# A change to a kernel

A Trainium2 kernel in raw Bass. Each change is traced through the code before it is run; then its result is given, and at the end why.

## The inputs

From the reference program:

~~~python
kernel_name = 'mk_flamingo_gated_d2_seqx_r8_3b70f5'
~~~

The reference program's inputs, by name, type and shape:

~~~text
x: float32 [32, 128, 128]
ctx_1024: float32 [32, 128, 128]
g_xattn: float32 [2]
g_ffn: float32 [2]
L0_xattn_ifgate_w: float32 [16, 384]
L0_xattn_ifgate_b: float32 [16]
L0_xattn_outnorm_w: float32 [128]
L0_ffn_W1: float32 [512, 128]
L0_ffn_b1: float32 [512]
L0_ffn_W2: float32 [128, 512]
L0_ffn_b2: float32 [128]
L1_ffn_gate_weight: float32 [8, 128]
L1_ffn_w1: float32 [8, 512, 128]
L1_ffn_b1: float32 [8, 512]
L1_ffn_w2: float32 [8, 128, 512]
L1_ffn_b2: float32 [8, 128]
~~~

## The kernel

This version passes the check below. Parts that the changes do not touch are left out, as marked.

~~~python
# ... lines 1 to 3 stand in the diff
F32 = mybir.dt.float32
BF16 = mybir.dt.bfloat16
I16 = mybir.dt.int16
I32 = mybir.dt.int32
U32 = mybir.dt.uint32
ALU = mybir.AluOpType
ACT = mybir.ActivationFunctionType
AX = mybir.AxisListType.X
P = 128
B = 32
D = 128
NH, DH = 8, 16
# ... lines 16 to 20 left out
KTH = 4 * 128 * 6
MAGIC = 12582912.0
BIG = 1e30
# ... lines 24 to 47 stand in the diff
NS = 2
def program(nc, x, ctx_, g_x, g_f, if_w, if_b, on_w, a_w1, a_b1, a_w2, a_b2, gate_w, m_w1, m_b1, m_w2, m_b2, out):
    with ExitStack() as stack:
        def sb(name, shape, dt=F32):
            return stack.enter_context(nc.sbuf_tensor(name, shape, dt))
        def sem(name):
            return stack.enter_context(nc.semaphore(name))
# ... lines 55 to 58 left out
        A = sb("A", [P, 16384])
        Bm = sb("Bm", [P, 14848])
        slab = sb("slab", [P, 2048])
        slab2 = sb("slab2", [P, 512])
        PS = stack.enter_context(nc.psum_tensor("PS", [P, 8, 512], F32))
# ... lines 64 to 78 left out
        mblk = Bm[:, 10752:12800].bitcast(BF16).rearrange("p (g h t) -> p g h t", g=G4, h=4)
        osq = A[:, 12288:13312].rearrange("p (n c) -> p n c", n=2)
        hid = A[:, 0:16384].rearrange("p (c t) -> p c t", c=NC)
        hq = Bm[:, 0:8192].bitcast(BF16).rearrange("p (c t) -> p c t", c=NC)
        xq = Bm[:, 8192:10240].bitcast(BF16)
        xqT = Bm[:, 10240:12288].bitcast(BF16)
        hqi = Bm[:, 0:8192].bitcast(I16).rearrange("p (c t) -> p c t", c=NC)
# ... lines 86 to 103 stand in the diff
        x4l = A[:, 6144:8192].bitcast(BF16)
        x4f = A[:, 8192:9216].rearrange("p (s t) -> p s t", s=2)
        hf = A[:, 9216:13312].rearrange("p (s c t) -> p s c t", s=2, c=NC)
        hh = A[:, 9216:13312].bitcast(BF16).rearrange("p (s c t w) -> p s c t w", s=2, c=NC, w=2)[:, :, :, :, 1]
        hl = A[:, 13312:15360].bitcast(BF16).rearrange("p (s c t) -> p s c t", s=2, c=NC)
# ... lines 109 to 111 left out
        w2l = kT_w2[:, 2048:4096].bitcast(BF16).rearrange("p (e c t) -> p e c t", e=E, c=NC)
        identf = sb("identf", [P, P])
        identb = sb("identb", [P, P], BF16)
# ... lines 115 to 121 stand in the diff
        pidx = sb("pidx", [P, 8], I32)
        hidx = sb("hidx", [P, 8], I32)
        hidf = sb("hidf", [P, 8])
        pm = sb("pm", [P, 16])
# ... lines 126 to 132 stand in the diff
        ifb_b = sb("ifb_b", [P, 16])
        onw_b = sb("onw_b", [P, D])
        tgr = sb("tgr", [P, 4])
        tg = sb("tg", [P, 4])
        ab1_n = Bm[0:NC, 9088:9216]
        ab2_b = sb("ab2_b", [P, D])
        gw_n = Bm[0:E, 9216:9344]
# ... lines 140 to 154 left out
        w2n = xn_w1[:, 512:1024]
        wtmp = xn_w1[:, 1024:2048]
        wqb = xn_w1[:, 3584:4096].bitcast(BF16)
# ... lines 158 to 165 stand in the diff
        eT = sb("eT", [P, 2, B])
        ec = sb("ec", [P, B])
        aa_tmp = Bm[:, 10752:14848].rearrange("p (b d) -> p b d", b=B)
        wraw = slab[:, 0:2048].rearrange("p (s c) -> p s c", s=4)
        lg = A[:, 15360:15616].rearrange("p (b e) -> p b e", b=B)
        gts = A[:, 15616:15872].rearrange("p (b e) -> p b e", b=B)
        gtT = A[0:32, 15872:16128].rearrange("p (s t) -> p s t", s=2)
# ... lines 173 to 178 left out
        S = {n: sem(n) for n in (
# ... lines 180 to 185 left out
            "gain_ready", "norm_step", "onto_step", "osq_done", "osum_done", "root_step", "roots_ready", "weighted", "x2_ready",
            "mm_ready", "mm_turned", "mm_global", "mm_spread", "scale_ready", "x_scaled", "xq_first", "xq_ready",
# ... lines 188 to 194 stand in the diff
            "gt_turned", "gt_kept", "gb_done", "gb_added", "h_ready", "h_gelu", "h_low_pool", "h_low_dve", "y_ready",
            "y_added", "stored")}
# ... lines 197 to 203 stand in the diff
            return PS[:, n, 0:256].bitcast(BF16)
        def g4(ap, g):
# ... lines 206 to 208 left out
        def rep(ap, n):
            return ap.unsqueeze(1).to_broadcast([ap.shape[0], n, ap.shape[1]])
# ... lines 211 to 220 left out
        def raw_load(sp, n):
            if n >= 4:
                sp.wait_ge(S["raw_turned"], n - 3)
            if n < E:
                dst, src = four(wraw[:, n % 4, :]), m_w1[n].rearrange("(c p) d -> p c d", c=NC)
            else:
                dst, src = wraw[:, n % 4, :], m_w2[n - E]
# ... lines 228 to 294 stand in the diff
            small = [(ifw_n, if_w), (ifb_b[:], if_b.partition_broadcast(P)),
                     (onw_b[:], on_w.partition_broadcast(P)),
# ... lines 297 to 299 left out
            for c in range(4):
                sp.dma_start(xs[:, 8 * c:8 * c + 8], x[8 * c:8 * c + 8].rearrange("b t d -> t b d")).then_inc(x_in[c], 16)
                sp.dma_start(cs[:, 8 * c:8 * c + 8], ctx_[8 * c:8 * c + 8].rearrange("b t d -> t b d")).then_inc(ctx_in[c], 16)
                if c == 0:
                    for dst, src in small:
                        sp.dma_start(dst, src).then_inc(S["small_in"], 16)
            sp.wait_ge(S["consts_made"], 1)
            for k in range(4):
                sp.dma_start(b2blk[8 * k:8 * k + 8, k, :], m_b2).then_inc(S["b2_in"], 16)
            sp.wait_ge(S["q_turned"], 2)
            sp.dma_start(w1n.rearrange("p (c d) -> p c d", c=NC), a_w1.rearrange("(c p) d -> p c d", c=NC)).then_inc(S["aw_in"], 16)
            sp.dma_start(w2n, a_w2).then_inc(S["aw_in"], 16)
# ... lines 312 to 322 stand in the diff
                sp.wait_ge(S["bias_added"], k + 1)
                sp.dma_start(out[4 * blk:4 * blk + 4].rearrange("b t d -> t b d"), g4(xs, blk)).then_inc(S["stored"], 16)
            for blk in range(3 * NS, G4):
                sp.wait_ge(S["y_added"], blk * E + (E + 2))
                sp.dma_start(out[4 * blk:4 * blk + 4].rearrange("b t d -> t b d"), g4(xs, blk)).then_inc(S["stored"], 16)
            sp.wait_ge(S["stored"], 16 * G4)
        @block.gpsimd
        def _(pool):
            steps = [0]
            def link(ins):
                steps[0] += 1
                ins.then_inc(S["pool_step"], 1)
                pool.wait_ge(S["pool_step"], steps[0])
            pool.memset(identf[:], 0.0)
            pool.memset(identb[:], 0.0)
            pool.memset(tri[:], 1.0)
            pool.memset(neg[:], 0.0)
            pool.memset(ones[:], 1.0)
# ... lines 341 to 347 stand in the diff
            pool.affine_select(out=identb[:], in_=identb[:], compare_op=ALU.not_equal, fill=1.0, base=0, pattern=line, channel_multiplier=-1)
            pool.affine_select(out=tri[:], in_=tri[:], compare_op=ALU.is_ge, fill=0.0, base=0, pattern=line, channel_multiplier=-1)
            pool.affine_select(out=neg[:], in_=neg[:], compare_op=ALU.is_ge, fill=-BIG, base=0, pattern=line, channel_multiplier=-1).then_inc(S["consts_made"], 1)
# ... lines 351 to 376 left out
            def onto(m):
                pool.tensor_tensor(g4(xs, m), g4(xs, m), four(osq[:, m % 2]), ALU.add).then_inc(S["x2_ready"], 1)
# ... lines 379 to 390 left out
            pool.wait_ge(S["ln_done"], G4 + 4)
            pool.wait_ge(S["ln_half"], 1)
# ... lines 393 to 407 stand in the diff
                pool.tensor_tensor(x4l[:, w], x4f[:, g % 2, :], x4h[:, w], ALU.subtract).then_inc(S["x4_split"], 1)
            def low(blk, e, c):
                pool.wait_ge(S["h_gelu"], blk * (E * NC) + (e * NC + c + 5))
                pool.tensor_tensor(hl[:, e % 2, c, :], hf[:, e % 2, c, :], hh[:, e % 2, c, :], ALU.subtract).then_inc(S["h_low_pool"], 1)
# ... lines 412 to 416 left out
        def _(act):
            steps = [0]
            def link(ins):
                steps[0] += 1
                ins.then_inc(S["act_step"], 1)
                act.wait_ge(S["act_step"], steps[0])
            def ln(n, halves=(0, 1)):
                for h in halves:
                    act.wait_ge(S["bn_done"], 2 * n + h + 1)
                    if n == 1 and h == 0:
                        w = slice(16 * h, 16 * h + 16)
                        link(act.activation(lnt[:, 5, w], lnt[:, 4, w], ACT.Ln, bias=cst[:, 0:1]))
                        act.activation(lnt[:, 7, w], lnt[:, 5, w], ACT.Exp, scale=-0.5).then_inc(S["ln_sqrt"], 1)
                        continue
                    act.activation(lnt[:, 5, 16 * h:16 * h + 16], lnt[:, 4, 16 * h:16 * h + 16], ACT.Sqrt, bias=cst[:, 0:1]).then_inc(S["ln_sqrt"], 1)
# ... lines 432 to 434 left out
            for g in range(G4):
                act.wait_ge(S["c_turned"], g + 1)
                act.activation(kT[:, 512 * g:512 * g + 512], bank(2 + g % 2), ACT.Copy).then_inc(S["k_kept"], 1)
                if g in (3, 4):
                    ln(0, (g - 3,))
            for g in range(G4):
# ... lines 441 to 444 left out
                act.activation(qT2[:, g % 2], bank(g % 2), ACT.Copy).then_inc(S["q_kept"], 1)
# ... lines 446 to 448 left out
            act.activation(pre, pre, ACT.Tanh, scale=1.0 / GATE_CAP).then_inc(S["gates_capped"], 1)
            act.wait_ge(S["gates_capped"], 1)
            link(act.activation(nlf, pre[:, :, NH:2 * NH], ACT.Exp, scale=-GATE_CAP))
            act.activation(nlf, nlf, ACT.Ln, bias=cst[:, 3:4]).then_inc(S["nlf_ready"], 1)
            fl = lambda v, w: v[:, w].rearrange("p g t -> p (g t)")
            for r in range(2):
                for w in range(2):
# ... lines 456 to 459 left out
                    act.activation(fl(av_cut, w), fl(av_res if r else av, w), ACT.Copy).then_inc(S["cut_done"], 1)
            act.wait_ge(S["left_over"], 3)
            act.activation(fl(av_part, 0), fl(av_res, 0), ACT.Identity, scale=pm[:, 4:5]).then_inc(S["part_ready"], 1)
            act.preload_act_table_set("natural_log_exp_and_others")
            act.wait_ge(S["m_tok_ready"], 1)
            act.activation(expnm[:], expnm[:], ACT.Exp).then_inc(S["expnm_ready"], 1)
            act.wait_ge(S["scale_ready"], 1)
            act.activation(wtmp[:, 0:HID], w1n, ACT.Identity, scale=qs[:, 2:3], bias=cst[:, 2:3])
            act.activation(wtmp[:, HID:2 * HID], w2n, ACT.Identity, scale=qs[:, 3:4], bias=cst[:, 2:3]).then_inc(S["w_scaled"], 1)
            def weights_exp(b, half):
# ... lines 470 to 472 left out
                act.activation(decay[b % 2][:, half, :], bank(half), ACT.Exp).then_inc(S["exp_done"], 1)
            def keep_turned(b):
# ... lines 475 to 477 left out
                act.activation(ot[:, b % 2].rearrange("p m t -> p (m t)"), bank(6, 0, 2 * P), ACT.Copy).then_inc(S["ot_kept"], 1)
            def keep(b):
# ... lines 480 to 482 left out
                own = bank(7, 0, 2 * P).rearrange("p (j w) -> p j w", j=NH)[:, :, 0:VW]
                act.activation(oall[:, b % 16, :].rearrange("p (j w) -> p j w", j=NH), own, ACT.Copy).then_inc(S["o_kept"], 1)
# ... lines 485 to 489 left out
            def roots(m):
# ... lines 491 to 496 left out
                act.wait_ge(S["root_step"], m + 1)
                act.activation(f(0), f(2), ACT.Exp, scale=-0.5).then_inc(S["roots_ready"], 1)
# ... lines 499 to 504 stand in the diff
                    ln(1, (0,))
                if b >= 1:
# ... lines 507 to 523 left out
            for n in range(2):
                act.wait_ge(S["wq_turned"], n + 1)
                dst = w1q if n == 0 else w2q.rearrange("p c d -> p (c d)")
                act.activation(dst, bankb(5 + n), ACT.Copy).then_inc(S["wq_kept"], 1)
            act.activation(gwarm, cst[:, 0:1], ACT.Gelu)
            def scale_x(c):
# ... lines 530 to 532 left out
                act.activation(xqi[:, w], xn_w1[:, w], ACT.Copy, scale=qs[:, 8:9]).then_inc(S["x_scaled"], 1)
# ... lines 534 to 536 left out
            for nb in range(G4):
                act.wait_ge(S["xq_turned"], nb + 1)
                act.activation(xqT[:, 512 * nb:512 * nb + 512], bankb(nb % 2), ACT.Copy).then_inc(S["xqT_kept"], 1)
                for c in range(NC):
                    act.wait_ge(S["ffn1_done"], NC * nb + c + 1)
                    act.activation(hid[:, c, 512 * nb:512 * nb + 512], bank(2 + c), ACT.Gelu, scale=qs[:, 12:13],
                                   bias=small_t[:, 80 + c:81 + c]).then_inc(S["gelu_done"], 1)
# ... lines 544 to 546 left out
            for nb in range(G4):
                w = slice(512 * nb, 512 * nb + 512)
                act.activation(hqi[:, :, w], hid[:, :, w], ACT.Copy, scale=qs[:, 16:17]).then_inc(S["h_scaled"], 1)
            ln(2, (0,))
            for g in range(G4):
# ... lines 552 to 556 left out
                act.activation(xT2[:, g % 2, :], bank(g % 2), ACT.Copy, scale=-2.0)
                act.activation(xTsq[:, g % 2, :], bank(g % 2), ACT.Square).then_inc(S["x3T_kept"], 1)
            for n in range(TURNS):
                j0, j1 = JB * n, min(JB * n + JB, QC)
                act.wait_ge(S["d_turned"], n + 1)
                own = bank(4 + n % 4, 0, NSTEP * (j1 - j0)).rearrange("p (j s) -> p j s", s=NSTEP)
                act.activation(dd[:, :, j0:j1].rearrange("p s j -> p j s"), own, ACT.Sqrt).then_inc(S["dist_kept"], 1)
# ... lines 564 to 588 stand in the diff
            def rest(n):
                act.wait_ge(S["w_left"], n + 1)
                act.activation(weights(n)[1][:, n % E], four(bank(4 + n % 4)), ACT.Copy).then_inc(S["w_split"], 1)
# ... lines 592 to 596 left out
            act.wait_ge(S["e_kept"], 1)
# ... lines 598 to 602 left out
            for g in range(G4):
# ... lines 604 to 610 left out
                act.activation(x4h[:, 512 * g:512 * g + 512], bank(6 + g % 2), ACT.Copy).then_inc(S["x4_kept"], 1)
            def gelu(blk, e):
                act.wait_ge(S["y_ready"], blk * E + (e + 1))
                for c in range(NC):
                    act.wait_ge(S["h_ready"], blk * (E * NC) + (e * NC + c + 1))
                    b1 = small_t[:, 48 + e * NC + c:49 + e * NC + c]
                    act.activation(hf[:, e % 2, c, :], bank(c), ACT.Gelu_apprx_tanh, bias=b1).then_inc(S["h_gelu"], 1)
            def keep_y(blk, e):
                act.wait_ge(S["y_ready"], blk * E + (e + 3))
                act.activation(ykept[:, bass.ds(blk * (512 * E) + e * 512, 512)], bank(4 + e % 2), ACT.Copy).then_inc(S["y_added"], 1)
# ... lines 621 to 627 left out
            for e in range(1, E + 2):
                if e < E:
                    gelu(NS, e)
                if e - 1 < G4:
                    act.wait_ge(S["gt_turned"], e)
                    act.activation(gtT[:, (e - 1) % 2, :], PS[0:32, 6, 0:P], ACT.Copy).then_inc(S["gt_kept"], 1)
                if e >= 2:
                    act.wait_ge(S["gb_done"], e - 1)
                    act.activation(gbias[:, 512 * (e - 2):512 * (e - 1)], bank(7), ACT.Copy).then_inc(S["gb_kept"], 1)
# ... lines 637 to 640 left out
        def _(dve):
            steps = [0]
            def link(ins):
                steps[0] += 1
                ins.then_inc(S["dve_step"], 1)
                dve.wait_ge(S["dve_step"], steps[0])
            def ts(out, a, s1, s2, op0, op1=ALU.bypass):
                return dve.tensor_scalar(out, a, s1, s2, op0, op1)
            def ln_stats(n, h):
# ... lines 650 to 657 left out
                dve.scalar_tensor_tensor(out=t(4), in0=t(2), scalar=1.0 / D, in1=t(6), op0=ALU.mult, op1=ALU.add).then_inc(S["bn_done"], 1)
# ... lines 659 to 685 left out
            def spread(n):
                dve.wait_ge(S["mm_turned"], n + 1)
                link(dve.tensor_reduce(gq[0:2, 0:1], PS[0:2, 7, 0:P], AX, ALU.max))
                ts(gq[0:2, 2:4], identf[0:2, 0:2], gq[0:2, 0:1], None, ALU.mult).then_inc(S["mm_global"], 1)
                dve.wait_ge(S["mm_spread"], n + 1)
                link(dve.tensor_copy(mm[:, 2:4], bank(7, P, P + 2)))
            def affine(o):
# ... lines 693 to 696 left out
                link(ts(q(2), q(0), mm[:, 3:4], MAGIC, ALU.mult, ALU.add))
                link(ts(q(2), q(2), MAGIC, -128.0, ALU.subtract, ALU.add))
                link(ts(q(2), q(2), -128.0, 127.0, ALU.max, ALU.min))
                ts(q(3), q(2), -1.0, 127.0, ALU.mult, ALU.add)
                link(ts(q(2), q(2), -1.0, -128.0, ALU.mult, ALU.add))
            dve.sem_inc(S["y_added"], 2)
# ... lines 703 to 714 stand in the diff
            ts(pm[:, 3:4], pidx[:, 1:2], 2.0, -1.0, ALU.is_ge, ALU.mult)
            ts(pm[:, 4:5], pidx[:, 1:2], 3.0, None, ALU.is_lt)
# ... lines 717 to 725 stand in the diff
                ts(selb[:, k, :], ones[:], pm[:, 6 + k:7 + k], None, ALU.mult)
                ins = ts(bmask[:, k], last(hpos[:, 0:4], P), pm[:, 6 + k:7 + k], None, ALU.mult)
# ... lines 728 to 733 left out
            for h in range(2):
# ... lines 735 to 739 left out
                if h == 0:
                    dve.wait_ge(S["small_turned"], 1)
                    link(dve.tensor_copy(small_t[:, 0:92], bank(6, 0, 92)))
                    dve.tensor_tensor(wkv[:], small_t[:, 16:32], small_t[:, 32:48], ALU.add).then_inc(S["small_kept"], 1)
# ... lines 744 to 756 left out
            dve.tensor_reduce(mm[:, 0:2], wtmp.rearrange("p (w c) -> p w c", w=2), AX, ALU.max).then_inc(S["mm_ready"], 1)
# ... lines 758 to 762 left out
            dve.tensor_tensor(pre, bank(4).rearrange("p (b w) -> p b w", b=B), pre, ALU.add).then_inc(S["gates_biased"], 1)
            spread(0)
            link(ts(qs[:, 0:2], mm[:, 2:4], 1.0 / 127.0, 1e-8, ALU.mult, ALU.max))
            dve.reciprocal(qs[:, 2:4], qs[:, 0:2]).then_inc(S["scale_ready"], 1)
# ... lines 767 to 783 left out
            def left_over(w, r, src):
                dve.wait_ge(S["cut_done"], 2 * r + w + 1)
                dve.scalar_tensor_tensor(out=fl(av_res, w), in0=fl(av_cut, w), scalar=pm[:, 2 + r:3 + r], in1=fl(src, w),
                                         op0=ALU.mult, op1=ALU.add).then_inc(S["left_over"], 1)
# ... lines 788 to 804 left out
            def weights_of(b, half):
# ... lines 806 to 809 left out
                dve.tensor_tensor(smat[:, b % 2, half, :].rearrange("p (j c) -> p j c", j=2),
                                  decay[b % 2][:, half, :].rearrange("p (j c) -> p j c", j=2),
                                  PS[:, 2 + 2 * half:4 + 2 * half, 0:256], ALU.mult).then_inc(S["prod_done"], 1)
# ... lines 813 to 821 left out
            def mean_squares(m):
# ... lines 823 to 825 left out
                dve.scalar_tensor_tensor(out=f(1), in0=f(1), scalar=1.0 / DH, in1=f(2), op0=ALU.mult, op1=ALU.add).then_inc(S["osum_done"], 1)
# ... lines 827 to 841 left out
            ts(expnm[:], expnm[:], 4.0, 4 * BACKEND_EPS, ALU.mult, ALU.add).then_inc(S["gain_ready"], 1)
            dve.wait_ge(S["gain_ready"], 1)
            for b in range(B):
# ... lines 845 to 851 left out
                if b == 0:
                    ts(wqb, wtmp, MAGIC, None, ALU.subtract).then_inc(S["wq_ready"], 1)
# ... lines 854 to 870 left out
            def late_norm(m):
# ... lines 872 to 877 left out
                dve.tensor_tensor(g4(xs, m), g4(xs, m), four(t), ALU.add).then_inc(S["x2_ready"], 1)
# ... lines 879 to 895 left out
            dve.tensor_reduce(mm[:, 0:2], hmm[:], AX, ALU.max).then_inc(S["mm_ready"], 1)
# ... lines 897 to 934 left out
            def add2(nb):
                dve.wait_ge(S["ffn2_done"], nb + 1)
                dve.scalar_tensor_tensor(out=g4(xs, nb), in0=four(bank(nb % 2)), scalar=qs[:, 13:14], in1=g4(xs, nb),
                                         op0=ALU.mult, op1=ALU.add).then_inc(S["ffn2_added"], 1)
# ... lines 939 to 966 left out
            for g in range(G4):
                dve.wait_ge(S["dsum_done"], g + 1)
# ... lines 969 to 1006 stand in the diff
                    ins = ts(path[:, b, :], pathm[:, b, :], eT[:, 1, b:b + 1], None, ALU.is_le)
                ins.then_inc(S["path_ready"], 1)
            def add_expanded(g):
                dve.wait_ge(S["expanded"], g + 1)
                dve.scalar_tensor_tensor(out=g4(xs, g), in0=four(bank(1 + g % 2)), scalar=tg[:, 1:2], in1=g4(xs, g),
                                         op0=ALU.mult, op1=ALU.add).then_inc(S["expanded_added"], 1)
# ... lines 1013 to 1069 left out
            def low_parts(blk, e):
                for c in range(NC):
                    dve.wait_ge(S["h_gelu"], blk * (E * NC) + (e * NC + c + 5))
                    dve.tensor_tensor(hl[:, e % 2, c, :], hf[:, e % 2, c, :], hh[:, e % 2, c, :], ALU.subtract).then_inc(S["h_low_dve"], 1)
# ... lines 1074 to 1082 left out
            def late_sum(j, e):
                for k in range(4):
# ... lines 1085 to 1089 left out
                    dve.scalar_tensor_tensor(out=row, in0=kept, scalar=gate, in1=row,
                                             op0=ALU.mult, op1=ALU.add).then_inc(S["late_added"], 1)
            def bias_sum(blk):
                rows = slice(512 * blk, 512 * blk + 512) if isinstance(blk, int) else bass.ds(blk * 512, 512)
                row = xs[:].rearrange("p b d -> p (b d)")[:, rows]
                dve.tensor_tensor(row, row, gbias[:, rows], ALU.add).then_inc(S["bias_added"], 1)
# ... lines 1096 to 1126 left out
        def _(pe):
# ... lines 1128 to 1130 left out
            def spread(n):
                pe.wait_ge(S["mm_ready"], n + 1)
                pe.transpose(PS[0:2, 7, 0:P], mm[:, 0:2], identf[:]).then_inc(S["mm_turned"], 1)
# ... lines 1134 to 1211 left out
            def scores(b):
                for r in range(4):
                    if b >= 1 and r % 2 == 0:
                        pe.wait_ge(S["prod_done"], 2 * b - 1 + r // 2)
                    rows = slice(32 * r, 32 * r + 32)
# ... lines 1217 to 1304 left out
            pe.wait_ge(S["turn_ready"], 1)
            pe.wait_ge(S["dsq_ready"], G4)
            for n in range(TURNS):
# ... lines 1308 to 1319 stand in the diff
                    pe.wait_ge(S["w_split"], n - 3)
                for c in range(NC):
                    ins = pe.matmul(bank(4 + n % 4, P * c, P * c + P), wraw[:, n % 4, P * c:P * c + P], identf[:],
# ... lines 1323 to 1328 left out
            for n in range(2 * E + 1):
                if n < 2 * E:
# ... lines 1331 to 1339 stand in the diff
                    pe.wait_ge(S["expanded_added"], g - 1)
                for k in range(4):
# ... lines 1342 to 1387 left out
            def gated_bias(e):
                if e - 1 < G4:
                    if e >= 2:
                        pe.wait_ge(S["gt_kept"], e - 1)
                    pe.transpose(PS[0:32, 6, 0:P], gts[:, 4 * e - 4:4 * e, :].rearrange("p b e -> p (b e)"), identf[:]).then_inc(S["gt_turned"], 1)
# ... lines 1393 to 1445 left out
~~~

## The check

Each version is built for the chip and then run in the instruction-level simulator with its race detector on. The run must end, and the outputs must be finite and agree with the reference within bounds. A version can fail by a data race, a semaphore race, a deadlock, NaN or inf, wrong values, a read of memory that it has not written, or a refusal by the build. The simulator fills memory that was never written with NaN and refuses most reads of bytes that still belong to an earlier tile. The race detector takes semaphore waits and drains, with what follows from them, as order. Queue order serves between TensorE's matmuls and transposes, except in the row-tile case below; on another engine it does not order a compute instruction's write after an earlier compute instruction's read, whatever the distance. It also counts as data races, when nothing orders them, two engines on one PSUM bank and 32-partition quadrant, reads included; two matmuls from different row tiles of one tiling mode into one bank and quadrant; and two Pool instructions in which different Q7 cores both read or both write the same 16 partitions, the cores being counted from each operand's start partition. A wait on an engine's compute instruction covers its earlier compute instructions. Most reads of SBUF or PSUM bytes last written under another tensor's name are refused, padding included.

## Change 1, to the kernel above

~~~diff
--- before.py
+++ after.py
@@ -1,3 +1,4 @@
+import math
 from contextlib import ExitStack
 import concourse.bass as bass
 import concourse.mybir as mybir
@@ -24,24 +25,24 @@
 LN_EPS, NORM_EPS, BACKEND_EPS = 1e-5, 1e-6, 5e-5
 GATE_CAP = 15.0
 VW = DH + 1
-QC = P // 4
+HALF = P // 2
+QC = P // 2
 LAG = 4
 EACH = 2
-NSTEP = P + 3 * LAG
+NSTEP = HALF + LAG
 RTW = QC + 1
 GROUPS = (NSTEP - LAG + EACH - 1) // EACH
-CHUNKS = [(0, 32), (32, 64), (64, 96), (96, 114), (114, 126), (126, 136), (136, 140)]
-NRC = len(CHUNKS)
-SCAN_AT = [4, 4, 4, 4, 4, 3, 0]
-TOP_AT = [8, 8, 8, 8, 7, 0, 0]
-DIAG, LEFT, CODE, KEEP, SCAN, CARRY, TOP, CUT = range(8)
-STAGES = [[DIAG, LEFT, CODE, KEEP, SCAN, CARRY, TOP] for c in range(NRC)]
-BACK = [sum(len(stages) for stages in STAGES[:c]) for c in range(NRC - 1)] + [0]
-PARTS = [[(q, max(a - LAG * q, 0), min(b - LAG * q, P)) for q in range(4) if min(b - LAG * q, P) > max(a - LAG * q, 0)]
-         for a, b in CHUNKS]
-K_IN = [16 * sum(len(parts) for parts in PARTS[c % 2:c + 1:2]) for c in range(NRC)]
-JB = 3
+PAIRS = NSTEP // 2
+MOVE = 4
+MOVES = HALF // MOVE
+JB = 7
 TURNS = (QC + JB - 1) // JB
+RADIX = 3.8
+LN_R = math.log(RADIX)
+UP_W, DIAG_W, MEET_W = 1.079, 0.5395, 1.5
+SLACK = 0.41
+LOG_A = 2.0 / (2.0 ** 23 * math.log2(RADIX))
+LOG_B = 2.0 * (HALF - 0.5 + (0.043 - 127.0) / math.log2(RADIX))
 XCUTS = [(512, 1024), (1024, 2048), (2048, 3072), (3072, 4096)]
 SHIFT = [31] + [29 - 2 * n for n in range(15)] + [0]
 ROUNDS = len(SHIFT)
@@ -86,18 +87,21 @@
         xqi = Bm[:, 8192:10240].bitcast(I16)
         xT2 = A[:, 4800:5824].rearrange("p (s t) -> p s t", s=2)
         xTsq = A[:, 5824:6848].rearrange("p (s t) -> p s t", s=2)
-        idw = A[:, 6848:6848 + 6 * LAG + P]
+        idw = A[:, 6848:6848 + 2 * LAG + HALF]
+        flip = idw[HALF:P, LAG:LAG + HALF]
         dsq = Bm[:, 0:4096].rearrange("p (b j) -> p b j", b=B)
         dd = A[:, QC:QC + NSTEP * QC].rearrange("p (s j) -> p s j", j=QC)
         mins = A[:, 0:NSTEP * QC].rearrange("p (s j) -> p s j", j=QC)
-        top_t = A[:, 5824:6880].rearrange("p (s j) -> p s j", j=RTW)
-        l_t = A[:, 6880:7392].bitcast(BF16).rearrange("p (s j) -> p s j", j=QC)
-        cq = A[:, 7904:8114].bitcast(BF16).rearrange("p (n s) -> p n s", n=3)
+        two_rows = lambda a: A[:, a:a + 2 * QC].bitcast(BF16).rearrange("p (k s j) -> p k s j", k=2, s=2)
+        u_t, l_t, m_t = two_rows(6944), two_rows(7072), two_rows(7200)
+        zt = A[HALF:P, 7328:7456]
+        rr = A[0:B, 7456:7456 + P + 1]
+        m64, tot, u64, w64 = (A[0:B, 7600 + P * k:7600 + P * k + P] for k in range(4))
+        crossing = A[0:B, 8112:8116]
+        rowm = A[0:2 * B, 7600:7600 + P]
+        et = A[HALF:P, 7328:7456]
         rt = Bm[:, 4096:4096 + (NSTEP + 1) * RTW].rearrange("p (s w) -> p s w", w=RTW)
-        g_t = Bm[:, 8800:9328].bitcast(BF16).rearrange("p (s j) -> p s j", j=RTW)
-        resets = Bm[:, 9328:9856].bitcast(BF16).rearrange("p (s j) -> p s j", j=RTW)
-        kd = [Bm[:, 9856 + 512 * k:10368 + 512 * k].bitcast(BF16).rearrange("p (s j) -> p s j", j=QC) for k in range(2)]
-        kb = A[:, 8192:16384].bitcast(BF16).rearrange("p (q i j) -> p q i j", q=4, i=P)
+        kb = A[:, 8192:8192 + NSTEP * QC].bitcast(BF16).rearrange("p (s j) -> p s j", j=P)
         path = Bm[:, 0:4096].rearrange("p (b j) -> p b j", b=B)
         x4 = A[:, 0:4096].rearrange("p (b d) -> p b d", b=B)
         x4h = A[:, 4096:6144].bitcast(BF16)
@@ -115,7 +119,8 @@
         tri = sb("tri", [P, P])
         neg = sb("neg", [P, P], BF16)
         iota2 = sb("iota2", [P, P])
-        iotaq = sb("iotaq", [P, QC], BF16)
+        pwf = sb("pwf", [P, P])
+        pwh = sb("pwh", [P, QC], BF16)
         identn = sb("identn", [P, P], BF16)
         ones = sb("ones", [P, P])
         selb = slab2[:, 0:256].bitcast(BF16).rearrange("p (k t) -> p k t", k=4)
@@ -126,7 +131,6 @@
         hneg = sb("hneg", [P, 8])
         hpos = sb("hpos", [P, 8])
         cst = sb("cst", [P, 8])
-        mhalf = sb("mhalf", [P, 32])
         bns = sb("bns", [P, B, 6])
         lnt = sb("lnt", [P, 8, B])
         ifw_n = Bm[0:16, 8704:9088]
@@ -158,8 +162,7 @@
         w1q = slab2[:, 0:256].bitcast(BF16)
         w2q = slab2[:, 256:512].bitcast(BF16).rearrange("p (c d) -> p c d", c=NC)
         aa = sb("aa", [P, B])
-        ee = sb("ee", [B, P + 4])
-        rowm = sb("rowm", [B, P])
+        ee = sb("ee", [2 * B, HALF + 1])
         pathm = Bm[:, 4096:8192].rearrange("p (b j) -> p b j", b=B)
         hmm = sb("hmm", [P, 2, B])
         selw = A[:, 16000:16384].bitcast(BF16).rearrange("p (k n) -> p k n", k=3)
@@ -188,7 +191,7 @@
             "xq_turned", "xqT_kept", "aw_in", "w_scaled", "wq_ready", "wq_turned", "wq_kept",
             "ffn1_done", "gelu_done", "h_scaled", "hq_ready", "b2_added", "ffn2_done", "ffn2_added",
             "x3T_turned", "x3T_kept", "dsum_done", "dsq_ready", "turn_ready", "d_turned", "dist_kept", "rt_ready", "row_done", "min_done", "edge_kept",
-            "back_done", "back_last", "carried", "kd_made",
+            "power_ready", "powers_made", "code_step", "w_moved", "meet_turned", "meet_kept", "meet_done", "meet_step", "crossed", "enter_ready", "track_logged",
             "track_done", "e_turned", "e_kept", "far_ready", "path_ready", "expanded", "expanded_added",
             "raw_turned", "raw_kept", "w_left", "w_split",
             "x4_turned", "x4_kept", "x4_split", "logits_done", "count_ready", "count_all", "gates_ready", "late_added", "bias_added", "gb_kept",
@@ -197,7 +200,6 @@
         x_in = [sem(f"x_in{c}") for c in range(4)]
         ctx_in = [sem(f"ctx_in{c}") for c in range(4)]
         raw_in = [sem(f"raw_in{c}") for c in range(4)]
-        k_in = [sem(f"k_in{c}") for c in range(2)]
         def bank(n, a=0, b=512):
             return PS[:, n, a:b]
         def bankb(n):
@@ -228,67 +230,6 @@
             sp.dma_start(dst, src).then_inc(raw_in[n % 4], 16)
         def weights(n):
             return (w1h, w1l) if n < E else (w2h, w2l)
-        def flat(t):
-            return t.rearrange("p s j -> p (s j)")
-        def back_at(c, stage):
-            return BACK[c] + STAGES[c].index(stage) + 1
-        def code(eng, c):
-            n = CHUNKS[c][1] - CHUNKS[c][0]
-            return eng.tensor_tensor(g_t[:, 0:n, 1:RTW], rep(iotaq[:], n), g_t[:, 0:n, 1:RTW], ALU.subtract)
-        def keep_code(eng, c):
-            n = CHUNKS[c][1] - CHUNKS[c][0]
-            return eng.tensor_tensor(g_t[:, 0:n, 1:RTW], g_t[:, 0:n, 1:RTW], l_t[:, 0:n], ALU.mult)
-        def steps_of(eng, c):
-            n = CHUNKS[c][1] - CHUNKS[c][0]
-            if c >= 2:
-                eng.wait_ge(k_in[c % 2], K_IN[c - 2])
-            return eng.tensor_tensor(kd[c % 2][:, 0:n], top_t[:, 0:n, 1:RTW], top_t[:, 0:n, 0:QC], ALU.subtract).then_inc(S["kd_made"], 1)
-        def back(dve, c, stage):
-            a, b = CHUNKS[c]
-            n = b - a
-            done = S["back_last" if c == NRC - 1 else "back_done"]
-            up, diag, left = rt[:, a:b, 1:RTW], rt[:, a:b, 0:QC], rt[:, a + 1:b + 1, 0:QC]
-            top = top_t[:, 0:n, 1:RTW]
-            carry = top_t[:, 0:n, 0:1]
-            if stage == DIAG:
-                dve.wait_ge(S["row_done"], b)
-                ins = dve.tensor_tensor(g_t[:, 0:n, 1:RTW], diag, up, ALU.is_le)
-            elif stage == LEFT:
-                ins = dve.tensor_tensor(l_t[:, 0:n], left, mins[:, a:b], ALU.is_ge)
-            elif stage == CODE:
-                dve.wait_ge(done, back_at(c, DIAG))
-                ins = code(dve, c)
-            elif stage == KEEP:
-                dve.wait_ge(done, back_at(c, CODE))
-                ins = keep_code(dve, c)
-            elif stage == SCAN:
-                dve.wait_ge(done, back_at(c, KEEP))
-                ins = dve.tensor_tensor_scan(flat(top_t[:, 0:n]), flat(resets[:, 0:n]), flat(g_t[:, 0:n]), 0.0, ALU.mult, ALU.max)
-            elif stage == CARRY:
-                if c == NRC - 1:
-                    dve.wait_ge(done, back_at(c, SCAN))
-                dve.wait_ge(S["carried"], min(c, NRC - 2) + 1)
-                ins = dve.tensor_reduce(top_t[:, 0:n, 0], cq[:, :, a:b].rearrange("p n s -> p s n"), AX, ALU.max)
-            elif stage == TOP:
-                dve.wait_ge(done, back_at(c, CARRY))
-                ins = dve.tensor_tensor(top, top, carry.to_broadcast([P, n, QC]), ALU.max)
-            else:
-                dve.wait_ge(done, back_at(c, TOP))
-                ins = steps_of(dve, c)
-                return
-            ins.then_inc(done, 1)
-        def back_part(dve, s):
-            for c, (a, b) in enumerate(CHUNKS[:-1]):
-                r = s - b
-                if r == TOP_AT[c] and c < NRC - 2:
-                    back(dve, c, CARRY)
-                    back(dve, c, TOP)
-                    back(dve, c, CUT)
-                for n, stage in enumerate((DIAG, LEFT, CODE, KEEP)):
-                    if r == n:
-                        back(dve, c, stage)
-                if r == SCAN_AT[c]:
-                    back(dve, c, SCAN)
         block = stack.enter_context(nc.Block())
         @block.sync
         def _(sp):
@@ -312,11 +253,6 @@
             sp.wait_ge(S["ffn2_added"], 1)
             for n in range(4):
                 raw_load(sp, n)
-            for c, (a, b) in enumerate(CHUNKS):
-                sp.wait_ge(S["kd_made"], c + 1)
-                for q, i0, i1 in PARTS[c]:
-                    s0 = i0 + LAG * q - a
-                    sp.dma_start(kb[0:B, q, i0:i1], kd[c % 2][32 * q:32 * q + 32, s0:s0 + i1 - i0]).then_inc(k_in[c % 2], 16)
             for n in range(4, 2 * E):
                 raw_load(sp, n)
             for k, blk in enumerate([*range(NS, 3 * NS), *range(NS)]):
@@ -341,7 +277,6 @@
             pool.iota(pidx[:, 0:1], [[0, 1]], base=0, channel_multiplier=1)
             pool.iota(hidx[:], [[1, 8]], base=0, channel_multiplier=0)
             pool.iota(iota2[:], [[2, P]], base=0, channel_multiplier=0, allow_small_or_imprecise_dtypes=True)
-            pool.memset(mhalf[:], -0.5)
             link(pool.memset(b2blk[:], 0.0))
             line = [[1, P]]
             pool.affine_select(out=identf[:], in_=identf[:], compare_op=ALU.not_equal, fill=1.0, base=0, pattern=line, channel_multiplier=-1)
@@ -393,15 +328,15 @@
             pool.tensor_tensor(xs[:], xs[:], rep(ab2_b[:], B), ALU.add).then_inc(S["b2_added"], 1)
             pool.wait_ge(S["hq_ready"], G4)
             link(pool.memset(idw, 0.0))
-            pool.tensor_copy(idw[:, 3 * LAG:3 * LAG + P], identf[:])
-            pool.memset(cq, 0.0).then_inc(S["turn_ready"], 1)
+            line = [[1, HALF]]
+            own = idw[:, LAG:LAG + HALF]
+            link(pool.affine_select(out=own, in_=own, compare_op=ALU.not_equal, fill=1.0, base=0, pattern=line, channel_multiplier=-1))
+            pool.affine_select(out=own, in_=own, compare_op=ALU.not_equal, fill=1.0, base=1 - P, pattern=line, channel_multiplier=1).then_inc(S["turn_ready"], 1)
             pool.wait_ge(S["ffn2_done"], G4)
             pool.memset(rt[:, 0, 1:RTW], BIG)
-            pool.memset(g_t[:, :, 0:1], 0.0)
-            pool.memset(resets, 1.0)
             link(pool.memset(rt[:, :, 0:1], BIG))
-            pool.memset(resets[:, :, 0:1], 0.0)
-            pool.memset(rt[0:B, 0, 0:1], 0.0).then_inc(S["rt_ready"], 1)
+            pool.memset(rr[:, 0:1], BIG)
+            pool.memset(rt[0:HALF, 0, 0:1], 0.0).then_inc(S["rt_ready"], 1)
             for g in range(G4):
                 pool.wait_ge(S["x4_kept"], g + 1)
                 w = slice(512 * g, 512 * g + 512)
@@ -499,6 +434,10 @@
             for b in range(B):
                 weights_exp(b, 0)
                 weights_exp(b, 1)
+                if b == 5:
+                    act.wait_ge(S["power_ready"], 1)
+                    act.activation(pwf[:], iota2[:], ACT.Exp, scale=0.5 * LN_R, bias=cst[:, 4:5]).then_inc(S["powers_made"], 1)
+                    act.activation(pwh[:], iota2[:, 0:QC], ACT.Exp, scale=0.5 * LN_R, bias=pm[:, 10:11]).then_inc(S["powers_made"], 1)
                 if b % 4 == 3 and b >= 7:
                     roots(b // 4 - 1)
                 if b == 26:
@@ -564,25 +503,24 @@
             def pass_edges(e):
                 s0, s1 = EACH * e, min(EACH * e + EACH, NSTEP - LAG)
                 act.wait_ge(S["row_done"], s1)
-                for q in range(3):
-                    ins = act.activation(rt[32 * q + 32:32 * q + 64, s0 + LAG + 1:s1 + LAG + 1, 0], rt[32 * q:32 * q + 32, s0 + 1:s1 + 1, QC], ACT.Copy)
-                ins.then_inc(S["edge_kept"], 1)
-            def pass_tops(c):
-                a, b = CHUNKS[c]
-                act.wait_ge(S["back_done"], back_at(c, SCAN))
-                for n in range(1, 4):
-                    s1 = min(b + LAG * n, NSTEP)
-                    if s1 <= a + LAG * n:
-                        break
-                    for q in range(4 - n):
-                        ins = act.activation(cq[32 * (q + n):32 * (q + n) + 32, n - 1, a + LAG * n:s1], top_t[32 * q:32 * q + 32, 0:s1 - LAG * n - a, QC], ACT.Copy)
-                ins.then_inc(S["carried"], 1)
+                act.activation(rt[HALF:P, s0 + LAG + 1:s1 + LAG + 1, 0], rt[0:HALF, s0 + 1:s1 + 1, QC], ACT.Copy).then_inc(S["edge_kept"], 1)
+            def move_codes(m):
+                s0 = LAG + MOVE * m
+                act.wait_ge(S["code_step"], 2 * (s0 + MOVE))
+                act.activation(kb[0:HALF, MOVE * m:MOVE * m + MOVE, QC:P], kb[HALF:P, s0:s0 + MOVE, 0:QC], ACT.Copy).then_inc(S["w_moved"], 1)
             act.wait_ge(S["rt_ready"], 1)
             for e in range(GROUPS):
                 pass_edges(e)
-                for c, (a, b) in enumerate(CHUNKS[:-1]):
-                    if e == min((b + SCAN_AT[c] - EACH) // EACH, GROUPS - 1):
-                        pass_tops(c)
+                if e >= 5 and e % 2:
+                    move_codes((e - 5) // 2)
+            act.wait_ge(S["meet_turned"], 1)
+            act.activation(zt[:, 0:HALF], PS[0:HALF, 0, 0:HALF], ACT.Copy).then_inc(S["meet_kept"], 1)
+            move_codes(MOVES - 2)
+            act.wait_ge(S["meet_turned"], 2)
+            act.activation(zt[:, HALF:P], PS[0:HALF, 1, 0:HALF], ACT.Copy).then_inc(S["meet_kept"], 1)
+            move_codes(MOVES - 1)
+            act.wait_ge(S["crossed"], 1)
+            act.activation(ee[B:2 * B, HALF:HALF + 1], crossing[:, 3:4], ACT.Copy, scale=MEET_W).then_inc(S["enter_ready"], 1)
             def high(n):
                 act.wait_ge(S["raw_turned"], n + 1)
                 act.activation(weights(n)[0][:, n % E], four(bank(4 + n % 4)), ACT.Copy).then_inc(S["raw_kept"], 1)
@@ -703,12 +641,13 @@
             dve.memset(cst[:, 0:1], LN_EPS)
             dve.memset(cst[:, 2:3], MAGIC)
             dve.memset(cst[:, 3:4], 1.0)
+            dve.memset(cst[:, 4:5], (0.5 - HALF) * LN_R)
             dve.wait_ge(S["consts_made"], 1)
             ts(pidx[:, 1:2], pidx[:, 0:1], 2, 3, ALU.logical_shift_right, ALU.bitwise_and)
             ts(pidx[:, 5:6], pidx[:, 0:1], 4, 3, ALU.logical_shift_right, ALU.bitwise_and)
             ts(pidx[:, 2:3], pidx[:, 0:1], 4, 1, ALU.logical_shift_right, ALU.bitwise_and)
             ts(pidx[:, 3:4], pidx[:, 0:1], 3, None, ALU.bitwise_and)
-            link(ts(pidx[:, 4:5], pidx[:, 0:1], 5, None, ALU.logical_shift_right))
+            link(ts(pidx[:, 4:5], pidx[:, 0:1], 6, None, ALU.logical_shift_right))
             ts(pm[:, 0:1], pidx[:, 2:3], 0.0, None, ALU.is_equal)
             ts(pm[:, 1:2], pidx[:, 2:3], 1.0, None, ALU.is_equal)
             ts(pm[:, 2:3], pidx[:, 1:2], 1.0, -1.0, ALU.is_ge, ALU.mult)
@@ -717,9 +656,10 @@
             dve.tensor_copy(pm[:, 5:6], pidx[:, 3:4])
             for k in range(4):
                 ts(pm[:, 6 + k:7 + k], pidx[:, 5:6], float(k), None, ALU.is_equal)
-            ts(pm[:, 10:11], pidx[:, 4:5], 2.0 * QC, None, ALU.mult)
+            ts(pm[:, 10:11], pidx[:, 4:5], QC * LN_R, (0.5 - HALF) * LN_R + math.log(DIAG_W), ALU.mult, ALU.add).then_inc(S["power_ready"], 1)
+            ts(pm[:, 11:12], pidx[:, 4:5], 1.0, -0.5, ALU.mult, ALU.add)
+            ts(pm[:, 12:13], pidx[:, 4:5], -2.0 * (P - 1) - 2.0 * SLACK, SLACK, ALU.mult, ALU.add)
             link(dve.tensor_copy(hidf[:], hidx[:]))
-            ts(iotaq[:], iota2[:, 0:QC], pm[:, 10:11], None, ALU.add)
             link(ts(hpos[:], hidf[:], pm[:, 5:6], None, ALU.is_equal))
             ts(hneg[:], hpos[:], -1.0, None, ALU.mult)
             for k in range(4):
@@ -969,38 +909,70 @@
                 for k in range(4):
                     ins = ts(dsq[:, 4 * g + k, :], bank(2 + g % 2, P * k, P * k + P), aa[:, 4 * g + k:4 * g + k + 1], 0.0, ALU.add, ALU.max)
                 ins.then_inc(S["dsq_ready"], 1)
-            dve.memset(ee[:], 2.0 * (P - 1))
+            def codes(k, part):
+                rows, n = slice(2 * k, 2 * k + 2), k % 2
+                if part == 0:
+                    ins = dve.tensor_tensor(u_t[:, n], rt[:, rows, 0:QC], rt[:, rows, 1:RTW], ALU.is_gt)
+                elif part == 1:
+                    ins = dve.tensor_tensor(l_t[:, n], rt[:, 2 * k + 1:2 * k + 3, 0:QC], mins[:, rows], ALU.is_ge)
+                elif part == 2:
+                    dve.wait_ge(S["code_step"], 4 * k + 2)
+                    ins = dve.tensor_tensor(m_t[:, n], l_t[:, n], rep(pwh[:], 2), ALU.mult)
+                else:
+                    dve.wait_ge(S["code_step"], 4 * k + 3)
+                    ins = dve.scalar_tensor_tensor(out=kb[:, rows, 0:QC], in0=u_t[:, n], scalar=1.0, in1=m_t[:, n], op0=ALU.add, op1=ALU.mult)
+                ins.then_inc(S["code_step"], 1)
+            dve.wait_ge(S["powers_made"], 2)
             dve.wait_ge(S["rt_ready"], 1)
             dve.wait_ge(S["dist_kept"], TURNS)
             for s in range(NSTEP):
                 if s:
                     dve.wait_ge(S["row_done"], s)
                 dve.tensor_tensor(mins[:, s], rt[:, s, 1:RTW], rt[:, s, 0:QC], ALU.min).then_inc(S["min_done"], 1)
-                back_part(dve, s)
+                if s >= 2:
+                    codes(s // 2 - 1, 2 * (s % 2))
                 if s >= LAG and (s - LAG) % EACH == 0:
                     dve.wait_ge(S["edge_kept"], (s - LAG) // EACH + 1)
                 dve.wait_ge(S["min_done"], s + 1)
                 dve.tensor_tensor_scan(rt[:, s + 1, 1:RTW], mins[:, s], dd[:, s], rt[:, s + 1, 0:1], ALU.min, ALU.add).then_inc(S["row_done"], 1)
-            for stage in (DIAG, LEFT):
-                back(dve, NRC - 1, stage)
-            for stage in (CARRY, TOP, CUT):
-                back(dve, NRC - 2, stage)
-            for stage in (CODE, KEEP, SCAN, CARRY, TOP, CUT):
-                back(dve, NRC - 1, stage)
-            for c in (NRC - 2, NRC - 1):
-                dve.wait_ge(k_in[c % 2], K_IN[c])
-            cols = lambda t: t.rearrange("p (q j) -> p q j", q=4)
-            for i in reversed(range(P)):
-                dve.scalar_tensor_tensor(out=cols(rowm[:]), in0=cols(iota2[0:B]), scalar=ee[:, i + 1:i + 2], in1=kb[0:B, :, i],
+                if s >= 2:
+                    codes(s // 2 - 1, 2 * (s % 2) + 1)
+            dve.wait_ge(S["row_done"], NSTEP)
+            for part in range(4):
+                codes(PAIRS - 1, part)
+            def meet(ins, i):
+                ins.then_inc(S["meet_step"], 1)
+                dve.wait_ge(S["meet_step"], i)
+            dve.wait_ge(S["meet_done"], 1)
+            rest = PS[0:B, 3, P:2 * P]
+            meet(dve.tensor_copy(rr[:, 1:P + 1], PS[0:B, 3, 0:P]), 1)
+            meet(dve.tensor_tensor(m64, rr[:, 0:P], rr[:, 1:P + 1], ALU.min), 2)
+            dve.tensor_tensor(u64, rr[:, 0:P], rr[:, 1:P + 1], ALU.is_gt)
+            meet(dve.tensor_tensor(tot, m64, rest, ALU.add), 3)
+            dve.scalar_tensor_tensor(out=w64, in0=u64, scalar=1.0, in1=pwf[0:B], op0=ALU.add, op1=ALU.mult)
+            meet(dve.tensor_reduce(crossing[:, 0:1], tot, AX, ALU.min), 4)
+            meet(dve.scalar_tensor_tensor(out=m64, in0=tot, scalar=crossing[:, 0:1], in1=pwf[0:B], op0=ALU.is_le, op1=ALU.mult,
+                                          accum_out=crossing[:, 1:2]), 5)
+            dve.reciprocal(crossing[:, 3:4], crossing[:, 1:2]).then_inc(S["crossed"], 1)
+            meet(dve.scalar_tensor_tensor(out=u64, in0=tot, scalar=crossing[:, 0:1], in1=w64, op0=ALU.is_le, op1=ALU.mult,
+                                          accum_out=crossing[:, 2:3]), 6)
+            meet(ts(ee[0:B, HALF:HALF + 1], crossing[:, 2:3], DIAG_W, None, ALU.mult), 7)
+            dve.wait_ge(S["code_step"], 4 * PAIRS)
+            dve.wait_ge(S["w_moved"], MOVES)
+            dve.wait_ge(S["enter_ready"], 1)
+            for i in reversed(range(HALF)):
+                dve.scalar_tensor_tensor(out=rowm[:], in0=pwf[0:2 * B], scalar=ee[:, i + 1:i + 2], in1=kb[0:2 * B, i],
                                          op0=ALU.is_le, op1=ALU.mult, accum_out=ee[:, i:i + 1]).then_inc(S["track_done"], 1)
-                dve.wait_ge(S["track_done"], P - i)
+                dve.wait_ge(S["track_done"], HALF - i)
             dve.wait_ge(S["e_turned"], 1)
-            ends = bank(0, 0, 2 * B).rearrange("p (w b) -> p w b", w=2)
+            ts(et, PS[0:HALF, 0, 0:P].bitcast(I32), LOG_A, LOG_B, ALU.mult, ALU.add).then_inc(S["track_logged"], 1)
+            dve.wait_ge(S["e_turned"], 2)
+            ends = bank(3, 0, 2 * B).rearrange("p (w b) -> p w b", w=2)
             link(dve.tensor_copy(eT[:, 0, :], ends[:, 0]))
-            dve.tensor_tensor(ec[:], eT[:, 0, :], ends[:, 1], ALU.add)
-            link(dve.tensor_tensor(eT[:, 1, :], ends[:, 1], eT[:, 0, :], ALU.subtract))
-            link(ts(eT[:, 1, :], eT[:, 1, :], 0.5, None, ALU.mult))
-            ts(ec[:], ec[:], -0.5, None, ALU.mult).then_inc(S["e_kept"], 1)
+            link(dve.tensor_tensor(ec[:], eT[:, 0, :], ends[:, 1], ALU.add))
+            link(dve.tensor_tensor(eT[:, 1, :], eT[:, 0, :], ends[:, 1], ALU.subtract))
+            link(ts(eT[:, 1, :], eT[:, 1, :], 0.5, SLACK, ALU.mult, ALU.add))
+            ts(ec[:], ec[:], pm[:, 11:12], pm[:, 12:13], ALU.mult, ALU.add).then_inc(S["e_kept"], 1)
             def path_of(g):
                 dve.wait_ge(S["far_ready"], g + 1)
                 for b in range(4 * g, 4 * g + 4):
@@ -1308,12 +1280,23 @@
                 if n >= 4:
                     pe.wait_ge(S["dist_kept"], n - 3)
                 for j in range(JB * n, min(JB * n + JB, QC)):
-                    for q in range(4):
-                        o = NSTEP * (j - JB * n)
-                        ins = pe.matmul(PS[32 * q:32 * q + 32, 4 + n % 4, o:o + NSTEP], dsq[:, :, QC * q + j],
-                                        idw[:, (3 - q) * LAG:(3 - q) * LAG + NSTEP], start=True, stop=True)
+                    o = NSTEP * (j - JB * n)
+                    for q in range(2):
+                        for c in range(2):
+                            rows, col = slice(HALF * c, HALF * c + HALF), P - 1 - QC * q - j if c else QC * q + j
+                            ins = pe.matmul(PS[64 * q + 32 * c:64 * q + 32 * c + 32, 4 + n % 4, o:o + NSTEP], dsq[rows, :, col],
+                                            idw[rows, (1 - q) * LAG:(1 - q) * LAG + NSTEP], start=True, stop=True)
                 ins.then_inc(S["d_turned"], 1)
             pe.wait_ge(S["dist_kept"], TURNS)
+            for q in range(2):
+                rows = slice(HALF * q, HALF * q + HALF)
+                pe.wait_ge(S["row_done"], HALF + LAG * q)
+                pe.transpose(PS[0:HALF, q, 0:HALF], rt[rows, HALF + LAG * q, 1:RTW], identf[rows, rows]).then_inc(S["meet_turned"], 1)
+            for q in range(2):
+                pe.wait_ge(S["meet_kept"], q + 1)
+                pe.matmul(PS[0:B, 3, QC * q:QC * q + QC], zt[:, HALF * q:HALF * q + B], identf[HALF:P, HALF:P], start=True, stop=True)
+                ins = pe.matmul(PS[0:B, 3, P + QC * (1 - q):P + QC * (1 - q) + QC], zt[:, HALF * q + B:HALF * q + 2 * B], flip, start=True, stop=True)
+            ins.then_inc(S["meet_done"], 1)
             def turn_weights(n):
                 pe.wait_ge(raw_in[n % 4], 16 * (n // 4 + 1))
                 if n >= 4:
@@ -1331,9 +1314,13 @@
                     turn_weights(n)
                 if n >= 1:
                     take_high(n - 1)
-            pe.wait_ge(S["track_done"], P)
-            pe.transpose(bank(0, 0, B), ee[:, 0:P], identf[0:B, 0:B])
-            pe.transpose(bank(0, B, 2 * B), ee[:, 1:P + 1], identf[0:B, 0:B]).then_inc(S["e_turned"], 1)
+            pe.wait_ge(S["track_done"], HALF)
+            pe.transpose(PS[0:HALF, 0, 0:HALF], ee[:, 1:HALF + 1], identf[0:2 * B, 0:2 * B])
+            pe.transpose(PS[0:HALF, 0, HALF:P], ee[:, 0:HALF], identf[0:2 * B, 0:2 * B]).then_inc(S["e_turned"], 1)
+            pe.wait_ge(S["track_logged"], 1)
+            logs = et.rearrange("p (w c b) -> p w c b", w=2, c=2)
+            pe.matmul(PS[0:HALF, 3, 0:2 * B], identf[HALF:P, HALF:P], logs[:, :, 0], start=True, stop=True)
+            pe.matmul(PS[HALF:P, 3, 0:2 * B], flip, logs[:, :, 1], start=True, stop=True).then_inc(S["e_turned"], 1)
             for g in range(G4):
                 pe.wait_ge(S["path_ready"], g + 1)
                 if g >= 2:
~~~

### Trace

1. Hunks in order.
- Constants: `HALF`=64, `QC`=64, `NSTEP`=68, `RTW`=65, `GROUPS`=32, `PAIRS`=34, `MOVES`=16, `JB`=7, `TURNS`=10, plus the radix 3.8 constants.
- Views in A and Bm: `idw`, `flip`, `u_t/l_t/m_t`, `zt`/`et`, `rr`, `m64..w64`, `crossing`, `rowm`, `kb`.
- Tensors: `pwf`, `pwh` and a smaller `ee` replace `iotaq`, `mhalf` and the old `ee`/`rowm`.
- Semaphores: `power_ready` to `track_logged` are added; `back_*`, `carried`, `kd_made`, `k_in` go.
- The helper functions and the SP loop that moved `kd` go.
- Pool: `idw` by two `affine_select`, `rr` and `rt` borders.
- ACT: powers at b==5, one edge copy, `move_codes`, `zt` copies, the entry value.
- DVE: `pm[:, 10:13]`, `codes`, the meeting, a 64-step track, logs.
- PE: distance matmuls in row tiles, meeting in banks 0, 1, 3, logs in bank 3.

2. Space. `dd` ends at 64+68*64=4416, below `xT2` at 4800. `idw` ends at 6920, `u_t/l_t/m_t` fill 6944..7328, `zt` ends at 7456, `rr` at 7585, `w64` at 8112, `crossing` at 8116, `kb` runs 8192..12544. `rt` ends at 4096+69*65=8581. Only `rowm` over `m64` and `et` over `zt` overlap. Named tensors shrink on balance.

3. Does `idw` select the right rows? After the linked memset, the first select puts 1 at x=p for p<64; the second has 1-128+p+x=0, so x=127-p for p>=64. The memset and first select are both linked, and `turn_ready` is on the second. For q=0 the offset is 4, so step s is row s; for q=1 it is 0, so s=row+4. The widest slice ends at 72, the width of `idw`. Columns for c=1 are 127-64q-j. This is a forward table on partitions 64q+b and a reversed one on 64q+32+b.

4. Do row tiles clash in PSUM? c=0 reads rows 0-63 and writes quadrants 0 and 2; c=1 reads rows 64-127 and writes quadrants 1 and 3. A quadrant never sees both row tiles. The Trainium skill's PSUM page puts the clearing by a starting matmul at bank and quadrant, and clears bits, not data; nothing accumulates here. Seven columns of 68 use 476 of 512 floats. The last turn has j=63 alone, so `dd` is filled.

5. Row scan. s=0 reads `rt[:,0]`: BIG, with 0 at column 0 of partitions 0-63. For q=1, steps 0-3 give BIG+0. At s=4 DVE waits `edge_kept` 1; ACT waits `row_done` 2 and writes rows 5 and 6. The last group, e=31, waits 64 and writes rows 67 and 68; s=66 waits 32. It closes without a cycle.

6. `codes`. s=2 gives k=0 parts 0 and 1, reading rt rows 0,1 and 1,2 under `row_done` 2; s=3 gives parts 2 and 3. s=67 gives k=32; k=33 follows `row_done` 68. Can the two-slot buffers be overwritten while read? Part 0 of k rewrites what part 3 of k-2 (count 4k-4) read, and part 3 of k-1 already waited 4k-1. Closed by `dve.wait_ge(S["code_step"], 4 * k + 3)`. `mins[s+1]` replaces only `dd[s]`, whose scan `row_done` covers.

7. `move_codes(m)` waits 2*(8+4m). m=0 waits 16, the end of k=3; m=13 runs at e=31; m=15 waits 136=4*34. It writes columns 64:128 of partitions 0-63 while DVE writes only 0:64. After its wait on `row_done` 12+4m ACT needs only codes issued at s=9+4m, so there is no cycle. DVE waits `w_moved` 16 before tracking.

8. Powers. `cst[:, 4:5]` and `pm[:, 10:11]` precede or carry `power_ready`; DVE had waited `consts_made`, so `iota2` is ordered for ACT too. Range: 63.5*ln 3.8 is 84.8, so values run 1.5e-37 to 6.7e36, normal in fp32 and bf16, also after factors 0.5395 and 1.5. The reciprocal stays in that range. No inf.

9. Meeting. PE transposes after `row_done` 64 and 68 into banks 0 and 1, from different row tiles but different banks. ACT copies to `zt`; PE waits `meet_kept` before each pair. All bank 3 matmuls read rows 64-127, one row tile. `flip` sends reverse index 64q+63-n to real column 64(1-q)+n, as the output slice states. ACT's moves 14 and 15 wait for codes issued before DVE waits `meet_done`. No deadlock.

10. DVE chain: copy(1), m64(2), u64 and tot(3), w64 and minimum(4), sum(5), reciprocal, sum(6), ee(7). u64 is rewritten at 6, after wait 4 covers its tot-time write, but its reader w64 also sits before the instruction of wait 4, so it is covered. m64's rewrite follows wait 3. `rr[:,0]` comes from Pool under `rt_ready`. Each instruction has at most one PSUM tensor input. Closed.

11. Does the power-weighted sum pick the right column? Lower terms add at most 1.079*0.357=0.385. Diagonal gives 0.54 to 0.925 times R^J, up gives 1.079 to 1.464. The threshold `pwf <= e` then admits J-1 (0.263) or J (1), never J+1 (3.8). bf16 rounding does not cross these margins. Row 0 keeps only column 0. The reverse entry is 1.5*R^(127-j), admitting exactly its column.

12. Track: i=63 reads `ee[:,64]`, lower half from DVE (wait 7), upper from ACT (`enter_ready`); i=32 waits `track_done` 32; i=0 waits 64. `accum_out` writes every column 0..63 before a read.

13. Logs. Doubled logs lie at 2J+0.11..0.61 for up or entry and 2J-0.93..-0.12 for diagonal, error about 0.045. The interval built is [left-0.82, right]. Left gives 2J-1.79 at worst, above 2J-2, and 2J-0.2 at most. Right: up stays at or above 2J+0.07, diagonal below 2J-0.07. For partitions 64-127, `pm[:,11]`=0.5 and `pm[:,12]`=-254-0.41 mirror the interval. The second `flip` matmul restores row order.

14. Reuse: `et` over `zt` is after `meet_done`. Bank 0's rewrite follows `meet_kept`, and bank 3's follows `track_done`. `e_turned` 2 depends on `track_logged`, so waits at 1 and 2 are distinct. Does `matmul` accept a 2-D output with the 3-D `logs[:, :, 0]`? Both have 64 free elements; no printed line settles the builder's view, so a small doubt stays. Other uses of `mhalf` would be in lines left out.

15. SP: with the `kd` loop gone, `raw_load(4..)` waits `raw_turned`, which PE gives once the meeting is over; DVE's scan needs nothing from it.

16. No fault was found. The riskiest new access is the read of `kb[0:2 * B, i]`, written by two engines, closed by the waits for `4 * PAIRS` and `MOVES`; next is the log decoding, whose margins hold in step 13. The forecast is a pass, with remaining doubt on builder shape rules.

Verdict before the run: it passes the check (chance of passing: 80 in 100).

### Result

The version passed the check. It also gave the right result on a Trainium2 chip.

## Why change 1 passed

A near version failed with a data race:

~~~text
PsumBankConflict: PSUM bank conflict (core 0): PE WRITE(PS) and the earlier Activation READ(PS) both use PSUM bank 0, partitions 0-31, and nothing orders them: the earlier instruction is Activation instruction #336 and engine PE is only synchronized with Activation instructions through #334.
Prior Instruction I-1196 : ACT Activation wait:S[meet_turned]>=1 out=[dt.float32@A_set+1055904:[[16384, 64], [1, 64]]] in=[dt.float32@PS_set:[[4096, 64], [1, 64]], 0, 1, 0] func=ActivationFunctionType.Copy  update:S[meet_kept]++1
[cut]
~~~

From that version to this one:

~~~diff
--- before.py
+++ after.py
@@ -518,5 +518,5 @@
             move_codes(MOVES - 2)
             act.wait_ge(S["meet_turned"], 2)
-            act.activation(zt[:, HALF:P], PS[0:HALF, 0, HALF:P], ACT.Copy).then_inc(S["meet_kept"], 1)
+            act.activation(zt[:, HALF:P], PS[0:HALF, 1, 0:HALF], ACT.Copy).then_inc(S["meet_kept"], 1)
             move_codes(MOVES - 1)
             act.wait_ge(S["crossed"], 1)
@@ -1292,5 +1292,5 @@
                 rows = slice(HALF * q, HALF * q + HALF)
                 pe.wait_ge(S["row_done"], HALF + LAG * q)
-                pe.transpose(PS[0:HALF, 0, HALF * q:HALF * q + HALF], rt[rows, HALF + LAG * q, 1:RTW], identf[rows, rows]).then_inc(S["meet_turned"], 1)
+                pe.transpose(PS[0:HALF, q, 0:HALF], rt[rows, HALF + LAG * q, 1:RTW], identf[rows, rows]).then_inc(S["meet_turned"], 1)
             for q in range(2):
                 pe.wait_ge(S["meet_kept"], q + 1)
~~~

The easiest place to break was the handover of the two meeting rows. ACT reads the first turned row from bank 0. PE issues its second transpose after `pe.wait_ge(S["row_done"], HALF + LAG * q)`, which is `row_done` 68 for q=1, and it waits for `meet_kept` only in the next loop. Nothing therefore orders the second transpose after ACT's first read.

In the near version both transposes wrote bank 0, in columns 0:64 and 64:128. The message pairs a PE write with ACT's earlier read of bank 0, partitions 0-31. It says that PE is synchronized with ACT only through #334, while the read is #336. That fits the code: `row_done` 68 reaches back to the last edge copy, and `move_codes(13)` and the read follow it (the numbering is likely, not printed).

`pe.transpose(PS[0:HALF, q, 0:HALF], ...` now puts the second row in bank 1, and ACT reads `PS[0:HALF, 1, 0:HALF]`. The two may overlap in time, but they never share a bank. The deciding rule is bank and 32-partition quadrant, whatever the columns. The check, the message and the Trainium skill's PSUM page all give it. By that page the near version would collide on a chip whenever the two accesses overlapped in time; not run. The later rewrite of bank 0 is held back by the waits on `meet_kept` and `track_done`.

The trace in hindsight. The forecast was right. Step 9 decided it with "from different row tiles but different banks". It applied this to the two PE writes only, and did not name the second transpose against ACT's unfinished read of bank 0, which is the pair that the near version failed on.

Step 2 is false in "Only `rowm` over `m64` and `et` over `zt` overlap": `mins` fills A 0..4352 over `dd` at 64..4416, as step 6 uses, and `x4l` fills 6144..8192. Step 8 is false in "6.7e36": 3.8 to the power 63.5 is about 6.55e36, so the range still holds.

The result settles step 14's doubts about the matmul's operand shape and about `mhalf` in left-out lines: the version builds and runs.

To carry over. When a change lets PE write a second PSUM result while ACT may still read the first, check that the two lie in different banks or quadrants, or that PE waits for that read; disjoint columns do not help.
